# A change to a kernel

A Trainium2 kernel in raw Bass. Each change is traced through the code before it is run; then its result is given, and at the end why.

## The inputs

From the reference program:

~~~python
kernel_name = 'mk_conv_attn_hybrid_d2_conv_nchw512_r4_289ad9'
~~~

The reference program's inputs, by name, type and shape:

~~~text
x: float32 [16, 128, 16, 16]
L0_conv_Wq: float32 [16, 128]
L0_conv_bq: float32 [16]
L0_conv_Wk: float32 [16, 128]
L0_conv_bk: float32 [16]
L0_conv_Wv: float32 [128, 128]
L0_conv_bv: float32 [128]
L0_conv_gamma: float32 [1]
L1_attn_Wq: float32 [128, 128]
L1_attn_Wk: float32 [128, 128]
L1_attn_Wv: float32 [128, 128]
L1_attn_Wo: float32 [128, 128]
L1_ffn_router_w: float32 [128, 8]
L1_ffn_router_b: float32 [8]
L1_ffn_w1: float32 [8, 128, 256]
L1_ffn_b1: float32 [8, 256]
L1_ffn_wg: float32 [8, 256, 256]
L1_ffn_bg: float32 [8, 256]
L1_ffn_wv: float32 [8, 256, 256]
L1_ffn_bv: float32 [8, 256]
L1_ffn_w2: float32 [8, 256, 128]
L1_ffn_b2: float32 [8, 128]
~~~

## The kernel

This version passes the check below. Parts that the changes do not touch are left out, as marked.

~~~python
from contextlib import ExitStack
import concourse.bass as bass
import numpy as np
from concourse import mybir
F32 = mybir.dt.float32
F32R = mybir.dt.float32r
BF16 = mybir.dt.bfloat16
U32 = mybir.dt.uint32
I32 = mybir.dt.int32
ALU = mybir.AluOpType
ACT = mybir.ActivationFunctionType
AX = mybir.AxisListType
B = 16
C = 128
N = 256
P = 128
TPB = N // P
NT = B * TPB
TOK = B * N
KD = 16
H = 8
HD = 16
E = 8
TOP = 2
FF = 256
# ... lines 26 to 30 left out
QROWS = STACK + 3
# ... lines 32 to 34 left out
ROW = C + 2
PAIR = 2 * P
SLOTS = TOK + PAIR
MAXT = TOK // PAIR
# ... lines 39 to 45 stand in the diff
PADS = E + SPARE
FIRST_COLS = (("gavg", P), ("ident", P), ("wkv", C + KD), ("wq", KD), ("bkv", C + KD), ("bq", 1), ("gamma", 1))
LATER_COLS = (("lower", P), ("awq", C), ("awk", C), ("awv", C), ("awo", 2 * C), ("rw", E), ("rb", E),
              ("target", 2 * NT), ("prefer", E), ("first_slot", E), ("step", MAXT), ("upto", E * E),
              ("tile_no", ST), ("powers", 8))
N_FIRST = sum(n for _, n in FIRST_COLS)
N_COLS = N_FIRST + sum(n for _, n in LATER_COLS)
def need(eng, sem, items, per=1, cap=None):
    v = items * per
    if isinstance(v, int):
        if cap is not None:
            v = min(v, cap * per)
        if v <= 0:
            return
    eng.wait_ge(sem, v)
def done(eng, sem, images, per=1, extra=0):
    v = images * per + extra
    if isinstance(v, int):
        v = min(v, B * per)
        if v <= 0:
            return
    eng.wait_ge(sem, v)
def waits_after(eng, met, waits, most=None):
# ... lines 69 to 93 left out
def at_step(t, at):
    return isinstance(t, int) and t == at
def within(j):
    return not isinstance(j, int) or 0 <= j < ST
def pick(t, i, n=1):
    return t[:, bass.ds(i, n), :].rearrange("p a n -> p (a n)")
def steps(eng, step, last):
    for t in range(FIRST):
        step(t, t % 2)
    with eng.Fori(FIRST, LAST - 1, 2) as i:
        for u in range(2):
# ... lines 105 to 114 stand in the diff
    pad.view(np.uint32)[:, :, C + 1] = TOP * TOK + np.arange(PADS * PAIR).reshape(PADS, PAIR)
    tok = NT * row[:, None, None] + np.arange(NT)[None, None, :] + TOK * np.arange(TOP)[None, :, None]
# ... lines 117 to 126 left out
def hybrid_block(nc, x, cols, w1_t, b1, wg, bg, wv, bv2, w2, b2, pad, out):
    ctx = ExitStack()
    with ctx:
        def sb(name, shape, dt=F32):
            return ctx.enter_context(nc.sbuf_tensor(name, shape, dt))
# ... lines 132 to 135 left out
        X = sb("X", [P, B, N])
        T = sb("T", [P, NT, C])
        A = sb("A", [P, E, 2 * FF])
        bias = sb("bias", [P, E, 4])
        w2s = sb("w2s", [P, E, FF // P, C])
        b2s = sb("b2s", [P, E, C])
# ... lines 142 to 144 left out
        ones = sb("ones", [P, P], BF16)
# ... lines 146 to 156 left out
        kvT = [sb(f"kvT{p}", [P, TPB, C + KD]) for p in range(2)]
# ... lines 158 to 175 left out
        oT = [sb(f"oT{p}", [P, 16, 32]) for p in range(2)]
        rden = [sb(f"rden{p}", [P, 16]) for p in range(2)]
        onrm = [sb(f"onrm{p}", [P, 16, 32]) for p in range(2)]
# ... lines 179 to 197 left out
        mask = [sb(f"mask{p}", [P, TPB, E], BF16) for p in range(2)]
        cum = [sb(f"cum{p}", [P, TPB, E], BF16) for p in range(2)]
# ... lines 200 to 203 left out
        bgvr = sb("bgvr", [4 * E, P])
# ... lines 205 to 224 stand in the diff
        prob = sb("prob", [P, H, TPB, N])
        MX = [ps(f"MX{i}", [P, 2, N]) for i in range(2)]
        EX = [ps(f"EX{i}", [P, 2, N]) for i in range(2)]
        PV = ps("PV", [P, 2, N])
        W = [ps(f"W{i}", [P, 512]) for i in range(3)]
        scr = nc.dram_tensor("qk_parts", (B, 6, P, N), BF16, kind="Internal").ap()
        slots = nc.dram_tensor("slots", (E * SLOTS + SPARE * PAIR, ROW), F32, kind="Internal").ap()
        res = nc.dram_tensor("res", (TOP * TOK + PADS * PAIR, C), F32, kind="Internal").ap()
        rows2 = [r[:, 0, :, 0:C] for r in rows]
        at, col = 0, {}
# ... lines 235 to 237 left out
        gavg, ident, wkv, wq, bkv_b = (col[k] for k in ("gavg", "ident", "wkv", "wq", "bkv"))
# ... lines 239 to 244 left out
        slot_step = col["step"]
        upto_c = col["upto"]
        tile_no = col["tile_no"]
        powers = col["powers"]
# ... lines 249 to 257 stand in the diff
        sg = [halves(t) for t in rest]
        gT = [sb(f"gT{p}", [P, FF // P, PAIR]) for p in range(2)]
        yb = [sb(f"yb{p}", [P, 2, C]) for p in range(2)]
# ... lines 261 to 275 stand in the diff
            g_eps g_rstd g_shift idb_ok xn_ok xs_ok kv_mm kv_ok q_mm q_ok vk_mm vk_ok out_mm x1_ok
            t1_mm T_ok bn1 agg1 nm1_ok ve1_ok rs1_ok nb1_ok tn1_ok t2_mm xnT_ok qk_mm hi_ok rest_ok
            mid_ok lo_ok v_mm v_ok vaug_ok parts_st stack_ld mx_mm mx_ok mp0 mr0 mp1 mp2 mT_mm mT_ok
# ... lines 279 to 285 stand in the diff
        s = {n: sem(n) for n in names}
        def pad_slots(eng, experts, pad_ok):
            eng.wait_ge(s["cnt_ok"], 1)
            for e in experts:
                n_e = eng.value_load(cnt_i[0:1, e:e + 1], min_val=0, max_val=TOK)
                eng.dma_start(slots[bass.ds(n_e + e * SLOTS, PAIR), :], pad[e]).then_inc(s[pad_ok], 16)
# ... lines 292 to 296 left out
        def _(sp):
# ... lines 298 to 316 left out
            def step(t, p):
# ... lines 318 to 345 left out
                                 parts[q][:]).then_inc(s["parts_st"], 16)
# ... lines 347 to 366 stand in the diff
                sp.wait_ge(s[f"res_st{lane}"], 32 * len(range(lane, ST, 4)))
            sp.wait_ge(s["xs_ok"], B)
            sp.wait_ge(s["pv_mm"], 2 * B)
# ... lines 370 to 381 left out
        def _(pool):
# ... lines 383 to 398 left out
            def scatter_rows(b, q, n):
                done_after(pool, met, (s["route"], b + 1, ROUTE), (s["copy_ok"], b + 1),
                           (s["tag_ok"], b + 1), (s["gate_ok"], b + 1))
                for k in range(TPB):
# ... lines 403 to 408 stand in the diff
                if live(b):
# ... lines 410 to 441 left out
                    root(b, q, nm1, ve1, rs1, nb1, "nm1_ok", "ve1_ok", "rs1_ok", "nb1_ok", "tn1_ok")
# ... lines 443 to 448 stand in the diff
                pool.tensor_tensor(rs[q][:], ve[q][:], neg_half[:, 0:TPB], ALU.pow).then_inc(s[rs_ok], 1)
                done(pool, s[nm_ok], b + 1)
# ... lines 451 to 462 stand in the diff
            act.dma_start(cs[:, N_FIRST:], cols[:, N_FIRST:]).then_inc(s["c_ld"], 16)
            def head_exp(b, h):
                done(act, s["ex_mm"], b, H, h + 1)
                done(act, s["pv_mm"], b - 1, 2, h // 4 + 1)
                act.activation(prob[:, h, :, :], EX[h % 2][:], ACT.Exp, scale=SCALE).then_inc(s["ex_ok"], 1)
# ... lines 468 to 473 left out
            def norm_plus_x(b, p):
                done(act, s["x1_ok"], b - 1)
                act.activation(xs[p][:], pick(X, b), ACT.Identity, scale=grstd1[:, bass.ds(b, 1)],
                               bias=gshift[:, bass.ds(b, 1)]).then_inc(s["xs_ok"], 1)
            def layer_norm(b, q, rs, nb, tn, nb_ok, tn_ok, used):
                done_after(act, (s["c_ld"], 16), (s[nb_ok], b + 1), (s[used], b - 1))
# ... lines 480 to 485 stand in the diff
# ... lines 486 to 498 left out
                if live(b):
                    done(act, s["vk_mm"], b + 1)
                    done(act, s["out_mm"], b - 1)
                    act.activation(vkz[q][0:KD, :], W[1][0:KD, 0:C], ACT.Copy,
# ... lines 503 to 508 stand in the diff
                b, q = t - 1, o
                if live(b):
                    done(act, s["qk_mm"], b + 1)
                    done(act, s["parts_st"], b - 1, 16)
                    act.copy(part(parts[q], 0), halves(W[0])).then_inc(s["hi_ok"], 1)
# ... lines 514 to 535 left out
                if live(b):
                    done(act, s["v_mm"], b + 1)
                    done(act, s["vaug_ok"], b - RING + 1)
                    act.copy(pick(vring, b % RING), W[2][:, 0:N]).then_inc(s["v_ok"], 1)
                b, q = t - 6, p
                if live(b):
                    done(act, s["route"], b, ROUTE, 1)
# ... lines 543 to 548 stand in the diff
                b, q = t, p
                if live(b):
                    done(act, s["t1_mm"], b + 1)
                    act.copy(pick(T, TPB * b, TPB), W[2][:, 0:N]).then_inc(s["T_ok"], 1)
# ... lines 553 to 569 left out
                if live(b):
# ... lines 571 to 610 stand in the diff
        @block.vector
        def _(dve):
# ... lines 613 to 641 left out
            def group_scales(lo, hi, again):
# ... lines 643 to 646 left out
                dve.tensor_scalar(grstd1[:, v], grstd[:, v], 1.0, None, ALU.add).then_inc(s["g_shift"], 1)
# ... lines 648 to 651 left out
# ... lines 652 to 657 stand in the diff
                return v.broadcast_to([P, v.shape[1], n])
            def along(v, k):
                return v.rearrange("p (o n) -> p o n", o=1).broadcast_to([P, k, v.shape[1]])
# ... lines 661 to 710 left out
            def send_to_slots(b, q):
# ... lines 712 to 715 left out
                for c in range(2):
                    dve.tensor_tensor(pickd[q][:, c], onehot[q][:, c], slot[q][:], ALU.mult).then_inc(s["route"], 1)
                rows_sent(dve, b - 2, q)
                done(dve, s["route"], b, ROUTE, ROUTE - 1)
                with nc.allow_low_precision(reason="slots are whole numbers, summed in float32"):
# ... lines 721 to 726 stand in the diff
                done(dve, s["mx_mm"], b, H, c + 1)
                if c == 0:
                    done(dve, s["mp2"], b - 1)
                dve.tensor_reduce(mneg[p][:, 2 * pair:2 * pair + 2, k], MX[c % 2][:], AX.X, ALU.max,
                                  negate=True).then_inc(s["mx_ok"], 1)
            def stats(b, q, st, ag, ve, nm, ready, bn, agg, ve_ok, nm_ok, used, route):
# ... lines 733 to 742 left out
                dve.tensor_scalar(nm[q][:], ag[q][:, :, 0], -1.0, None, ALU.mult).then_inc(s[nm_ok], 1)
            def step(t, p):
                o = 1 - p
                m = live(t - 3)
                def row_maxima(*cs):
# ... lines 748 to 753 stand in the diff
# ... lines 754 to 759 left out
                if live(b):
                    done(dve, s["pv_mm"], b + 1, 2)
                    done(dve, s["onrm_ok"], b - 1)
                    dve.transpose(oT[q][:].rearrange("p a r -> p (a r)"),
                                  PV[:].rearrange("p a n -> p (a n)")).then_inc(s["oT_ok"], 1)
                    done(dve, s["oT_ok"], b + 1)
# ... lines 766 to 771 stand in the diff
                    done(dve, s["onrm_ok"], b + 1)
# ... lines 773 to 778 stand in the diff
# ... lines 779 to 792 left out
                def maximum(c):
                    next(route, None)
# ... lines 795 to 800 stand in the diff
# ... lines 801 to 803 left out
                    dve.tensor_tensor(x1[q][:], W[1][:, 0:N], xs[q][:], ALU.add).then_inc(s["x1_ok"], 1)
# ... lines 805 to 822 left out
                if at_step(t, 1):
# ... lines 824 to 831 stand in the diff
                    dve.wait_ge(s["bgvT_ok"], 1)
                if folds(t):
# ... lines 834 to 895 stand in the diff
                v = slice(g * (NT // 8), (g + 1) * (NT // 8))
                dve.tensor_tensor(y0[:, v, :], y0[:, v, :], y1[:, v, :], ALU.add).then_inc(s["sum"], 1)
        @block.tensor
        def _(pe):
# ... lines 900 to 933 left out
            def weigh(b, q, g):
# ... lines 935 to 938 left out
                for k in range(TPB):
                    for j in range(4):
                        mm = pe.matmul(PV[32 * j:32 * j + 32, g, :], vaug[q][:, k, 4 * g + j, :],
                                       prob[:, 4 * g + j, k, :], start=(k == 0), stop=(k == TPB - 1))
# ... lines 943 to 948 stand in the diff
# ... lines 949 to 973 left out
                if live(b):
# ... lines 975 to 977 left out
                    pe.matmul(W[2][:, 0:TPB * E], tri[:], mask[q][:].rearrange("p k e -> p (k e)"),
# ... lines 979 to 984 stand in the diff
# ... lines 985 to 1001 left out
                if live(b):
# ... lines 1003 to 1005 left out
                    done(pe, s["route"], t - 7, ROUTE, ROUTE - 3)
# ... lines 1007 to 1012 stand in the diff
                    pe.matmul(W[0][:, 0:N], awq, xnT[q][:], start=True, stop=True)
                    pe.matmul(W[0][:, N:2 * N], awk, xnT[q][:], start=True, stop=True).then_inc(s["qk_mm"], 1)
# ... lines 1015 to 1021 left out
                if live(b):
# ... lines 1023 to 1026 left out
                    for k in range(TPB):
# ... lines 1028 to 1033 stand in the diff
                    done(pe, s["q_ok"], t + 1)
# ... lines 1035 to 1042 left out
                if live(b):
# ... lines 1044 to 1046 left out
                    pe.matmul(W[1][:, 0:N], vkz[q][:], qz[q][:], start=True, stop=True).then_inc(s["out_mm"], 1)
                exps(1)
# ... lines 1049 to 1054 stand in the diff
                    for k in range(TPB):
# ... lines 1056 to 1083 left out
                if folds(t):
                    done(pe, s["t2_ok"], t - 4)
                    done(pe, s["rest_ok"], t)
                    for n in range(4):
                        for k in range(FF // P):
# ... lines 1089 to 1137 stand in the diff
                for k in range(4):
# ... lines 1139 to 1177 left out
~~~

## The check

Each version is built for the chip and then run in the instruction-level simulator with its race detector on. The run must end, and the outputs must be finite and agree with the reference within bounds. A version can fail by a data race, a semaphore race, a deadlock, NaN or inf, wrong values, a read of memory that it has not written, or a refusal by the build. The simulator fills memory that was never written with NaN and refuses most reads of bytes that still belong to an earlier tile.

## Change 1, to the kernel above

~~~diff
--- before.py
+++ after.py
@@ -39,7 +39,14 @@
 ST = 39
 assert ST >= (TOP * TOK + E * (PAIR - 1)) // PAIR
 LANES = 12
-WORDS = -(-ST // 8)
+EARLY = 16
+SEEN = 12
+assert EARLY <= -(-(TOP * SEEN * N - E * (PAIR - 1)) // PAIR) and EARLY % 8 == 0
+LATE = ST - EARLY
+EARLY_WORDS = EARLY // 8
+WORDS = -(-LATE // 8)
+TAB_STEP = SEEN + 7
+RES_STEP = {0: 20, 1: 20, 2: 21, 3: 21, 4: 21, 5: 21, 6: 21}
 ROUTE = 22
 GN_FIRST = 4
 SPARE = ST - TOP * TOK // PAIR
@@ -105,10 +112,17 @@
             step(i + u, u)
     for t in range(LAST, last):
         step(t, t % 2)
-def expert_words(eng, packed):
-    return [eng.value_load(packed[0:1, g:g + 1], min_val=0, max_val=E ** 8 - 1) for g in range(WORDS)]
+def expert_words(eng, packed, n):
+    return [eng.value_load(packed[0:1, g:g + 1], min_val=0, max_val=E ** 8 - 1) for g in range(n)]
 def expert_of(eng, words, j):
-    return eng.snap((words[j // 8] // E ** (j % 8)) % E)
+    g = j // 8 if j < EARLY else EARLY_WORDS + (j - EARLY) // 8
+    return eng.snap((words[g] // E ** (j % 8)) % E)
+def tile_banks(MX, EX, PV, W, j):
+    early = j < EARLY
+    gate = EX[j % 2][:]
+    val = MX[1][:] if early or j % 2 == 1 else W[0][:].rearrange("p (a n) -> p a n", a=2)
+    y = PV[:].rearrange("p a n -> p (a n)") if early else W[1 + j % 2][:]
+    return gate, val, y[:, 0:2 * C].rearrange("p (k c) -> p k c", c=C)
 def constants():
     row = np.arange(P)
     pad = np.zeros((PADS, PAIR, ROW), np.float32)
@@ -205,20 +219,41 @@
         bgvT = sb("bgvT", [P, 4 * E])
         w1s = sb("w1s", [P, FF // P, C])
         wgv = sb("wgv", [P, FF // P, 2 * FF])
+        e_cend = sb("e_cend", [P, E], BF16)
+        e_cnt = sb("e_cnt", [P, E])
+        e_cmp = sb("e_cmp", [P, E, MAXT])
+        e_full = sb("e_full", [P, E])
+        e_upto = sb("e_upto", [P, E, E])
+        e_ends = sb("e_ends", [P, E])
+        e_past = sb("e_past", [P, EARLY, E])
+        e_pastn = sb("e_pastn", [P, EARLY, E])
+        e_te = sb("e_te", [P, EARLY])
+        e_tstart = sb("e_tstart", [P, EARLY])
+        e_toff = sb("e_toff", [P, EARLY])
+        e_toff2 = sb("e_toff2", [P, EARLY])
+        e_te8 = sb("e_te8", [P, EARLY_WORDS, 8])
+        e_packed = sb("e_packed", [P, EARLY_WORDS], I32)
+        e_table = sb("e_table", [P, EARLY], I32)
+        e_start = sb("e_start", [P, E])
+        e_upper = sb("e_upper", [P, E])
+        taken = sb("taken", [P, E + 1])
+        step_of = sb("step_of", [P, E])
+        left = sb("left", [P, E])
+        shift = sb("shift", [P, E])
         cend = sb("cend", [P, E], BF16)
         cnt = sb("cnt", [P, E])
         cnt_i = sb("cnt_i", [P, E], I32)
         tiles_e = sb("tiles_e", [P, E])
         upto = sb("upto", [P, E, E])
         ends = sb("ends", [P, E])
-        te = sb("te", [P, ST])
-        tstart = sb("tstart", [P, ST])
-        toff = sb("toff", [P, ST])
-        toff2 = sb("toff2", [P, ST])
+        te = sb("te", [P, LATE])
+        tstart = sb("tstart", [P, LATE])
+        toff = sb("toff", [P, LATE])
+        toff2 = sb("toff2", [P, LATE])
         te1 = sb("te1", [P, WORDS * 8])
         te8 = sb("te8", [P, WORDS, 8])
         packed = sb("packed", [P, WORDS], I32)
-        table_b = sb("table_b", [P, ST], I32)
+        table_b = sb("table_b", [P, LATE], I32)
         qst = sb("qst", [P, RING, H * N], BF16)
         kst = sb("kst", [P, RING, H * N], BF16)
         vring = sb("vring", [P, RING, TPB * C])
@@ -249,9 +284,9 @@
         bgv = bgvT[:].rearrange("p (n e k) -> p e n k", n=2, e=E)
         def pair_of_rows(t, flat):
             return t[:].rearrange(flat)[:, 0:2 * ROW].rearrange("p (k c) -> p k c", c=ROW)
-        xt = ([pair_of_rows(t, "p k n -> p (k n)") for t in kvT] + [pair_of_rows(t, "p a r -> p (a r)") for t in oT]
-              + [pair_of_rows(t, "p a r -> p (a r)") for t in onrm]
-              + [sb(f"xt{p}", [P, 2, ROW])[:] for p in range(LANES - 6)])
+        xt = ([sb(f"xt{p}", [P, 2, ROW])[:] for p in range(LANES - 6)]
+              + [pair_of_rows(t, "p k n -> p (k n)") for t in kvT] + [pair_of_rows(t, "p a r -> p (a r)") for t in oT]
+              + [pair_of_rows(t, "p a r -> p (a r)") for t in onrm])
         target = [t[:, :, C + 1:C + 2].bitcast(U32) for t in xt]
         xT = [sb(f"xT{p}", [P, PAIR]) for p in range(2)]
         Ae = [sb(f"Ae{p}", [P, 2 * FF]) for p in range(2)]
@@ -261,15 +296,14 @@
         ys = [sb(f"ys{p}", [P, 2, C]) for p in range(4)]
         y0 = X[:].rearrange("p b n -> p (b n)").rearrange("p (t c) -> p t c", c=C)
         spare = prob[:].rearrange("p h k n -> p (h k n)")
-        past = spare[:, 0:ST * E].rearrange("p (j e) -> p j e", e=E)
-        pastn = spare[:, ST * E:2 * ST * E].rearrange("p (j e) -> p j e", e=E)
+        past = spare[:, 0:LATE * E].rearrange("p (j e) -> p j e", e=E)
+        pastn = spare[:, ST * E:ST * E + LATE * E].rearrange("p (j e) -> p j e", e=E)
         cmp_ = spare[:, 2 * ST * E:2 * ST * E + E * MAXT].rearrange("p (e j) -> p e j", e=E)
         y1 = prob[:].rearrange("p h k n -> p (h k n)").rearrange("p (t c) -> p t c", c=C)
         banks = [t[:].rearrange("p a n -> p (a n)") for t in (*MX, *EX)] + [
             PV[:].rearrange("p a n -> p (a n)"), W[0][:], W[1][:], W[2][:]]
-        gate_b = [t[:] for t in EX]
-        val_b = [PV[:], W[0][:].rearrange("p (a n) -> p a n", a=2)]
-        y_b = [W[1 + p][:, 0:2 * C].rearrange("p (k c) -> p k c", c=C) for p in range(2)]
+        def tile_psum(j):
+            return tile_banks(MX, EX, PV, W, j)
         fin = [t[:].rearrange("p r n -> p (r n)").bitcast(F32)[:, 0:B // 2 * N].rearrange("p (b n) -> p b n", n=N)
                for t in (qst, kst)]
         names = """x_ld0 x_ld1 x_ld2 x_ld3 f_ld c_ld z_pool z_dve g_bn g_ag g_sq g_m2 g_mm g_all g_sqm g_var
@@ -279,7 +313,7 @@
             mrow_ld ex_mm ex_ok pv_mm oT_ok rden_ok onrm_ok ao_ok wo_mm t2_ok bn2 agg2 nm2_ok ve2_ok
             rs2_ok nb2_ok tn2_ok t3_mm x2T_ok rt_mm lg_ok z_cum ones_ok w_ld fold_ld bgv_ld bgvT_mm bgvT_ok
             fold_mm A_ok fbias_mm bias_ok route lexp_ok rank_mm copy_ok tag_ok gate_ok
-            row_st0 row_st1 cend_ok cnt_mm cnt_ok tab tab_ok pad_st pad2_st slot_ld0 slot_ld1
+            row_st0 row_st1 e_cend_ok e_cnt_mm e_cnt_ok e_tab e_tab_ok taken_ok cend_ok cnt_mm cnt_ok tab tab_ok pad_st slot_ld0 slot_ld1
             slot_ld2 slot_ld3 slot_ld4 slot_ld5 slot_ld6 slot_ld7 slot_ld8 slot_ld9 slot_ld10 slot_ld11 xT_mm xT_ok Ae_ok gate_mm val_mm sg_ok gT_ok
             y_mm yb_ok ys_ok b2_ld res_st0 res_st1 res_st2 res_st3 sum fin_mm fin_ok out_st
             y_ld0 y_ld1 y_ld2 y_ld3""".split()
@@ -347,20 +381,26 @@
                 if folds(t) and folds(t + 1):
                     load_expert(t + 1)
             steps(sp, step, B + 5)
-            pad_slots(sp, range(E // 2), "pad_st")
+            sp.wait_ge(s["e_tab_ok"], 2)
             sp.wait_ge(s["vk_mm"], B)
-            sp.wait_ge(s["pad_st"], 16 * (E // 2 + 1))
-            sp.wait_ge(s["pad2_st"], 16 * (E // 2))
             for p in range(2):
-                sp.wait_ge(s[f"row_st{p}"], 16 * 4 * B // 2)
-            sp.wait_ge(s["tab_ok"], 2)
-            sp.wait_ge(s["onrm_ok"], B)
-            sp.wait_ge(s["ao_ok"], B)
+                sp.wait_ge(s[f"row_st{p}"], 16 * 4 * SEEN // 2)
             for j in range(ST):
+                if j == 8:
+                    sp.wait_ge(s["onrm_ok"], B)
+                    sp.wait_ge(s["ao_ok"], B)
+                if j == LANES:
+                    pad_slots(sp, range(E), "pad_st")
+                if j == EARLY:
+                    sp.wait_ge(s["pad_st"], 16 * (E + 1))
+                    for p in range(2):
+                        sp.wait_ge(s[f"row_st{p}"], 16 * 4 * B // 2)
+                    sp.wait_ge(s["tab_ok"], 2)
                 if j >= LANES:
                     i = j - LANES
                     sp.wait_ge(s[f"res_st{i % 4}"], 32 * (i // 4 + 1))
-                first = sp.value_load(table_b[0:1, j:j + 1], min_val=0, max_val=E * SLOTS + (SPARE - 1) * PAIR)
+                at = e_table[0:1, j:j + 1] if j < EARLY else table_b[0:1, j - EARLY:j - EARLY + 1]
+                first = sp.value_load(at, min_val=0, max_val=E * SLOTS + (SPARE - 1) * PAIR)
                 sp.dma_start(xt[j % LANES], slots[bass.ds(first, PAIR), :].rearrange("(p k) c -> p k c", k=2)
                              ).then_inc(s[f"slot_ld{j % LANES}"], 16)
             for lane in range(4):
@@ -403,6 +443,12 @@
                     pool.indirect_dma_start(
                         out=slots, out_offset=bass.IndirectOffsetOnAxis(ap=dest[q][:, n, k:k + 1], axis=0),
                         in_=rows[q][:, n, k, :], in_offset=None).then_inc(s[f"row_st{q}"], 16)
+            def res_rows(j):
+                for k in range(2):
+                    pool.wait_ge(s["ys_ok"], 2 * j + k + 1)
+                    pool.indirect_dma_start(
+                        out=res, out_offset=bass.IndirectOffsetOnAxis(ap=target[j % LANES][:, k, :], axis=0),
+                        in_=ys[j % 4][:, k, :], in_offset=None).then_inc(s[f"res_st{j % 4}"], 16)
             def step(t, p):
                 o = 1 - p
                 b, q = t - 5, o
@@ -443,6 +489,9 @@
                 b, q = t - 5, o
                 if live(b):
                     root(b, q, nm2, ve2, rs2, nb2, "nm2_ok", "ve2_ok", "rs2_ok", "nb2_ok", "tn2_ok")
+                for j in range(ST):
+                    if at_step(t, RES_STEP.get(j)):
+                        res_rows(j)
             def root(b, q, nm, ve, rs, nb, nm_ok, ve_ok, rs_ok, nb_ok, used):
                 done(pool, s[used], b - 1, TPB)
                 done(pool, s[ve_ok], b + 1)
@@ -451,12 +500,8 @@
                 done(pool, s[rs_ok], b + 1)
                 pool.tensor_tensor(nb[q][:], nm[q][:], rs[q][:], ALU.mult).then_inc(s[nb_ok], 1)
             steps(pool, step, B + 7)
-            for j in range(ST):
-                for k in range(2):
-                    pool.wait_ge(s["ys_ok"], 2 * j + k + 1)
-                    pool.indirect_dma_start(
-                        out=res, out_offset=bass.IndirectOffsetOnAxis(ap=target[j % LANES][:, k, :], axis=0),
-                        in_=ys[j % 4][:, k, :], in_offset=None).then_inc(s[f"res_st{j % 4}"], 16)
+            for j in range(len(RES_STEP), ST):
+                res_rows(j)
         @block.scalar
         def _(act):
             act.dma_start(cs[:, 0:N_FIRST], cols[:, 0:N_FIRST]).then_inc(s["f_ld"], 16)
@@ -480,6 +525,40 @@
                 for k in range(TPB):
                     act.activation(tn[:, k, :], pick(T, TPB * b + k), ACT.Identity, scale=rs[q][:, k:k + 1],
                                    bias=nb[q][:, k:k + 1]).then_inc(s[tn_ok], 1)
+            words = []
+            def tile_inputs(i):
+                if within(i):
+                    act.wait_ge(s["xT_mm"], i + 1)
+                    need(act, s["val_mm"], i - 1)
+                    act.copy(xT[i % 2][:], MX[0][:, 0, :]).then_inc(s["xT_ok"], 1)
+            def tile_gates(j):
+                if within(j):
+                    q = j % 2
+                    e = expert_of(act, words, j)
+                    need(act, s["gT_ok"], j - 1, 2)
+                    act.wait_ge(s["gate_mm"], j + 1)
+                    for k in range(2):
+                        act.activation(sg[q][:, k, :], tile_psum(j)[0][:, k, :], ACT.Silu,
+                                       bias=bias[:, bass.ds(e, 1), k:k + 1].rearrange("p o n -> p (o n)")
+                                       ).then_inc(s["sg_ok"], 1)
+            def tile_rows(i):
+                if within(i):
+                    if i >= 4:
+                        act.wait_ge(s[f"res_st{i % 4}"], 32 * (i // 4))
+                    act.wait_ge(s["yb_ok"], i + 1)
+                    for k in range(2):
+                        act.activation(ys[i % 4][:, k, :], yb[i % 2][:, k, :], ACT.Copy,
+                                       scale=xt[i % LANES][:, k, C:C + 1]).then_inc(s["ys_ok"], 1)
+            def tile(j):
+                if j not in (EARLY - 2, EARLY - 1):
+                    tile_inputs(j + 2)
+                tile_gates(j)
+                tile_rows(j - 1)
+                if j == EARLY - 2:
+                    act.wait_ge(s["tab_ok"], 2)
+                    words.extend(expert_words(act, packed, WORDS))
+                if j in (EARLY - 2, EARLY - 1):
+                    tile_inputs(j + 2)
             def step(t, p):
                 o = 1 - p
                 e = live(t - 4)
@@ -503,6 +582,8 @@
                                    scale=gamma_c).then_inc(s["vk_ok"], 1)
                 b, q = t - 6, p
                 if live(b):
+                    if at_step(t, 21):
+                        tile(3)
                     done(act, s["t3_mm"], b + 1)
                     done(act, s["rt_mm"], b - 1)
                     act.copy(x2T[q][:], W[2][:, 0:N]).then_inc(s["x2T_ok"], 1)
@@ -543,6 +624,14 @@
                     for k in range(TPB):
                         act.activation(lexp[q][:, k, :], lg[q][:, k, :], ACT.Exp,
                                        bias=lneg[q][:, k, :]).then_inc(s["lexp_ok"], 1)
+                if at_step(t, 20):
+                    act.wait_ge(s["e_tab_ok"], 2)
+                    words.extend(expert_words(act, e_packed, EARLY_WORDS))
+                    for j in range(3):
+                        tile(j)
+                if at_step(t, 21):
+                    for j in range(4, 9):
+                        tile(j)
                 if e:
                     for h in range(3):
                         head_exp(t - 4, h)
@@ -571,40 +660,19 @@
                     done(act, s["mT_mm"], b + 1)
                     done(act, s["mrow_ld"], b - 1, 48)
                     act.copy(mrow[q][:], W[2][0:3 * H * TPB, 0:P // 2].bitcast(BF16)).then_inc(s["mT_ok"], 1)
+                if at_step(t, 19):
+                    act.wait_ge(s["lo_ok"], B)
+                    act.wait_ge(s["bias_ok"], E)
+                    tile(-2)
+                    tile(-1)
             act.wait_ge(s["f_ld"], 16)
             act.wait_ge(s["c_ld"], 16)
             act.wait_ge(s["g_shift"], 2)
             norm_x(0, 0)
             norm_plus_x(0, 0)
             steps(act, step, B + 6)
-            pad_slots(act, range(E // 2, E), "pad2_st")
-            act.wait_ge(s["tab_ok"], 2)
-            words = expert_words(act, packed)
-            act.wait_ge(s["lo_ok"], B)
-            act.wait_ge(s["bias_ok"], E)
-            for j in range(-2, ST + 1):
-                i, q = j + 2, j % 2
-                if within(i):
-                    need(act, s["xT_mm"], i + 1)
-                    need(act, s["val_mm"], i - 1)
-                    act.copy(xT[q][:], MX[q][:, 0, :]).then_inc(s["xT_ok"], 1)
-                i, q = j, j % 2
-                if within(i):
-                    e = expert_of(act, words, i)
-                    need(act, s["gT_ok"], i - 1, 2)
-                    act.wait_ge(s["gate_mm"], i + 1)
-                    for k in range(2):
-                        act.activation(sg[q][:, k, :], gate_b[q][:, k, :], ACT.Silu,
-                                       bias=bias[:, bass.ds(e, 1), k:k + 1].rearrange("p o n -> p (o n)")
-                                       ).then_inc(s["sg_ok"], 1)
-                i, q = j - 1, (j - 1) % 2
-                if within(i):
-                    if i >= 4:
-                        act.wait_ge(s[f"res_st{i % 4}"], 32 * (i // 4))
-                    act.wait_ge(s["yb_ok"], i + 1)
-                    for k in range(2):
-                        act.activation(ys[i % 4][:, k, :], yb[q][:, k, :], ACT.Copy,
-                                       scale=xt[i % LANES][:, k, C:C + 1]).then_inc(s["ys_ok"], 1)
+            for j in range(9, ST + 1):
+                tile(j)
             for n, bank in enumerate(banks):
                 act.wait_ge(s["fin_mm"], n + 1)
                 act.copy(pick(fin[n // 4], 2 * (n % 4), 2), bank).then_inc(s["fin_ok"], 1)
@@ -652,6 +720,7 @@
             dve.tensor_copy(idb[:], ident).then_inc(s["idb_ok"], 1)
             group_scales(0, GN_FIRST, 0)
             dve.wait_ge(s["c_ld"], 16)
+            dve.wait_ge(s["b2_ld"], 16)
             dve.tensor_copy(tri[:], col["lower"]).then_inc(s["idb_ok"], 1)
             dve.wait_ge(s["z_cum"], 2)
             def over(v, n):
@@ -721,6 +790,69 @@
                     dve.tensor_reduce(dest[q][:].rearrange("p c k -> p (c k)"),
                                       pickd[q][:].rearrange("p c k e -> p (c k) e"), AX.X,
                                       ALU.add).then_inc(s["route"], 1)
+            words = []
+            def tile_weights(i):
+                if within(i):
+                    need(dve, s["val_mm"], i - 1)
+                    dve.tensor_copy(Ae[i % 2][:], pick(A, expert_of(dve, words, i))).then_inc(s["Ae_ok"], 1)
+            def tile_products(j):
+                if within(j):
+                    q = j % 2
+                    e = expert_of(dve, words, j)
+                    need(dve, s["y_mm"], j - 1)
+                    dve.wait_ge(s["val_mm"], j + 1)
+                    for k in range(2):
+                        dve.wait_ge(s["sg_ok"], 2 * j + k + 1)
+                        dve.scalar_tensor_tensor(gT[q][:, k, :], tile_psum(j)[1][:, k, :],
+                                                 bias[:, bass.ds(e, 1), 2 + k:3 + k].rearrange("p o n -> p (o n)"),
+                                                 sg[q][:, k, :], ALU.add, ALU.mult).then_inc(s["gT_ok"], 1)
+            def tile_rows(i):
+                if within(i):
+                    e = expert_of(dve, words, i)
+                    need(dve, s["ys_ok"], i - 1, 2)
+                    dve.wait_ge(s["y_mm"], i + 1)
+                    dve.tensor_tensor(yb[i % 2][:], tile_psum(i)[2], b2s[:, bass.ds(e, 1), :].broadcast_to([P, 2, C]),
+                                      ALU.add).then_inc(s["yb_ok"], 1)
+            def tile(j):
+                if j not in (EARLY - 2, EARLY - 1):
+                    tile_weights(j + 2)
+                tile_products(j)
+                tile_rows(j - 1)
+                if j == EARLY - 2:
+                    words.extend(expert_words(dve, packed, WORDS))
+                if j in (EARLY - 2, EARLY - 1):
+                    tile_weights(j + 2)
+            def table_of_full_tiles():
+                n_tab = [0]
+                def tab(ins):
+                    n_tab[0] += 1
+                    ins.then_inc(s["e_tab"], 1)
+                    dve.wait_ge(s["e_tab"], n_tab[0])
+                tab(dve.tensor_reduce(e_full[:], e_cmp[:], AX.X, ALU.add))
+                tab(dve.tensor_tensor(e_upto[:], along(e_full[:], E), upto_c.rearrange("p (a b) -> p a b", a=E),
+                                      ALU.mult))
+                tab(dve.tensor_reduce(e_ends[:], e_upto[:], AX.X, ALU.add))
+                tab(dve.tensor_tensor(e_past[:], tile_no[:, 0:EARLY].rearrange("p (j o) -> p j o", o=1)
+                                      .broadcast_to([P, EARLY, E]), along(e_ends[:], EARLY), ALU.is_ge))
+                tab(dve.tensor_reduce(e_te[:], e_past[:], AX.X, ALU.add))
+                tab(dve.tensor_tensor(e_pastn[:], e_past[:], along(e_full[:], EARLY), ALU.mult))
+                tab(dve.tensor_reduce(e_tstart[:], e_pastn[:], AX.X, ALU.add))
+                tab(dve.tensor_tensor(e_toff[:], tile_no[:, 0:EARLY], e_tstart[:], ALU.subtract))
+                tab(dve.tensor_scalar(e_toff2[:], e_toff[:], float(PAIR), None, ALU.mult))
+                dve.scalar_tensor_tensor(e_table[:], e_te[:], float(SLOTS), e_toff2[:], ALU.mult,
+                                         ALU.add).then_inc(s["e_tab_ok"], 1)
+                tab(dve.tensor_tensor(e_te8[:], e_te[:].rearrange("p (g u) -> p g u", u=8), along(powers, EARLY_WORDS),
+                                      ALU.mult))
+                with nc.allow_low_precision(reason="whole numbers below 2 ** 24, summed in float32"):
+                    dve.tensor_reduce(e_packed[:], e_te8[:], AX.X, ALU.add).then_inc(s["e_tab_ok"], 1)
+                tab(dve.tensor_tensor(e_start[:], e_ends[:], e_full[:], ALU.subtract))
+                tab(dve.tensor_scalar(e_upper[:], e_ends[:], float(EARLY), None, ALU.min))
+                tab(dve.memset(taken[:, E:E + 1], 0.0))
+                tab(dve.scalar_tensor_tensor(taken[:, 0:E], e_start[:], float(EARLY), e_upper[:], ALU.min,
+                                             ALU.subtract))
+                dve.tensor_tensor(step_of[:], taken[:, 0:E], taken[:, 1:E + 1], ALU.subtract).then_inc(s["taken_ok"], 1)
+                dve.wait_ge(s["e_tab_ok"], 2)
+                words.extend(expert_words(dve, e_packed, EARLY_WORDS))
             met = (s["x_ld0"], 16)
             def row_max(b, p, c):
                 k, pair = c // 4, c % 4
@@ -748,6 +880,10 @@
                     if m:
                         for c in cs:
                             row_max(t - 3, o, c)
+                if at_step(t, SEEN + 6):
+                    done(dve, s["route"], SEEN - 1, ROUTE, ROUTE - 4)
+                    dve.tensor_tensor(e_cend[:], cum[(SEEN - 1) % 2][:, 1], mask[(SEEN - 1) % 2][:, 1],
+                                      ALU.add).then_inc(s["e_cend_ok"], 1)
                 row_maxima(0)
                 b, q = t, p
                 if live(b):
@@ -766,6 +902,8 @@
                     dve.reciprocal(rden[q][:], oT[q][:, :, HD]).then_inc(s["rden_ok"], 1)
                 if live(t - 7):
                     send_to_slots(t - 7, o)
+                if at_step(t, 21):
+                    tile(3)
                 row_maxima(1, 2)
                 b, q = t - 5, o
                 if live(b):
@@ -773,6 +911,15 @@
                     done(dve, s["wo_mm"], b - 1)
                     dve.transpose(ao[q][:].rearrange("p a n -> p (a n)"),
                                   onrm[q][:].rearrange("p a r -> p (a r)")).then_inc(s["ao_ok"], 1)
+                if at_step(t, SEEN + 6):
+                    dve.wait_ge(s["e_cnt_mm"], 1)
+                    dve.tensor_scalar(e_cnt[:], W[0][:, 0:E], 1.0 - PAIR, None, ALU.add).then_inc(s["e_cnt_ok"], 1)
+                    dve.wait_ge(s["e_cnt_ok"], 1)
+                    dve.tensor_tensor(e_cmp[:], e_cnt[:].rearrange("p (e o) -> p e o", o=1).broadcast_to([P, E, MAXT]),
+                                      along(slot_step, E), ALU.is_gt).then_inc(s["e_cnt_ok"], 1)
+                if at_step(t, SEEN + 7):
+                    dve.wait_ge(s["e_cnt_ok"], 2)
+                    table_of_full_tiles()
                 if at_step(t, 2):
                     group_variance(GN_FIRST, B, 1)
                 b, q = t - 1, o
@@ -795,6 +942,13 @@
                     row_maxima(c)
                     next(route, None)
                 next(route, None)
+                if at_step(t, 20):
+                    tile(0)
+                if at_step(t, 21):
+                    for j in range(4, 9):
+                        tile(j)
+                        for _ in range(5):
+                            next(route, None)
                 row_maxima(3, 4)
                 b, q = t, p
                 if live(b):
@@ -824,8 +978,16 @@
                     channel_moments(GN_FIRST, B, 1)
                 if at_step(t, 2):
                     group_scales(GN_FIRST, B, 1)
+                if at_step(t, 20):
+                    tile(1)
+                    for _ in range(5):
+                        next(route, None)
+                    tile(2)
                 for _ in route:
                     pass
+                if at_step(t, 19):
+                    tile(-2)
+                    tile(-1)
                 if at_step(t, 0):
                     dve.wait_ge(s["bgvT_mm"], 1)
                     dve.tensor_copy(bgvT[:], MX[1][:, 0, 0:4 * E]).then_inc(s["bgvT_ok"], 1)
@@ -834,62 +996,49 @@
                     need(dve, s["fbias_mm"], t + 1)
                     dve.tensor_tensor(bias[:, t, :].rearrange("p (n k) -> p n k", n=2),
                                       W[0][:, 0:4].rearrange("p (n k) -> p n k", n=2), bgv[:, t], ALU.add).then_inc(s["bias_ok"], 1)
+                if at_step(t, 21):
+                    done(dve, s["route"], B - 1, ROUTE, ROUTE - 4)
+                    dve.tensor_tensor(cend[:], cum[1][:, 1], mask[1][:, 1], ALU.add).then_inc(s["cend_ok"], 1)
             steps(dve, step, B + 7)
             n_tab = [0]
             def tab(ins):
                 n_tab[0] += 1
                 ins.then_inc(s["tab"], 1)
                 dve.wait_ge(s["tab"], n_tab[0])
-            dve.tensor_tensor(cend[:], cum[1][:, 1], mask[1][:, 1], ALU.add).then_inc(s["cend_ok"], 1)
             dve.wait_ge(s["cnt_mm"], 1)
             dve.wait_ge(s["pv_mm"], 2 * B)
             tab(dve.tensor_copy(cnt[:], W[0][:, 0:E]))
             dve.tensor_copy(cnt_i[:], cnt[:]).then_inc(s["cnt_ok"], 1)
+            tile(9)
             tab(dve.tensor_tensor(cmp_, cnt[:].rearrange("p (e o) -> p e o", o=1).broadcast_to([P, E, MAXT]),
                                   along(slot_step, E), ALU.is_gt))
             tab(dve.tensor_reduce(tiles_e[:], cmp_, AX.X, ALU.add))
-            tab(dve.tensor_tensor(upto[:], along(tiles_e[:], E), upto_c.rearrange("p (a b) -> p a b", a=E),
-                                  ALU.mult))
+            dve.wait_ge(s["taken_ok"], 1)
+            tab(dve.tensor_tensor(left[:], tiles_e[:], taken[:, 0:E], ALU.add))
+            tile(10)
+            tab(dve.tensor_tensor(upto[:], along(left[:], E), upto_c.rearrange("p (a b) -> p a b", a=E), ALU.mult))
+            tab(dve.tensor_tensor(shift[:], left[:], step_of[:], ALU.subtract))
             tab(dve.tensor_reduce(ends[:], upto[:], AX.X, ALU.add))
-            tab(dve.tensor_tensor(past, tile_no.rearrange("p (j o) -> p j o", o=1).broadcast_to([P, ST, E]),
-                                  along(ends[:], ST), ALU.is_ge))
+            tab(dve.tensor_tensor(past, tile_no[:, 0:LATE].rearrange("p (j o) -> p j o", o=1)
+                                  .broadcast_to([P, LATE, E]), along(ends[:], LATE), ALU.is_ge))
             tab(dve.tensor_reduce(te[:], past, AX.X, ALU.add))
-            tab(dve.tensor_tensor(pastn, past, along(tiles_e[:], ST), ALU.mult))
+            tile(11)
+            tab(dve.tensor_tensor(pastn, past, along(shift[:], LATE), ALU.mult))
             tab(dve.tensor_reduce(tstart[:], pastn, AX.X, ALU.add))
-            tab(dve.tensor_tensor(toff[:], tile_no, tstart[:], ALU.subtract))
+            tab(dve.scalar_tensor_tensor(toff[:], tile_no[:, 0:LATE], taken[:, 0:1], tstart[:], ALU.subtract,
+                                         ALU.subtract))
             tab(dve.tensor_scalar(toff2[:], toff[:], float(PAIR), None, ALU.mult))
             dve.scalar_tensor_tensor(table_b[:], te[:], float(SLOTS), toff2[:], ALU.mult,
                                      ALU.add).then_inc(s["tab_ok"], 1)
+            tile(12)
             tab(dve.memset(te1[:], 0.0))
-            tab(dve.tensor_scalar(te1[:, 0:ST], te[:], float(E - 1), None, ALU.min))
+            tab(dve.tensor_scalar(te1[:, 0:LATE], te[:], float(E - 1), None, ALU.min))
             tab(dve.tensor_tensor(te8[:], te1[:].rearrange("p (g u) -> p g u", u=8), along(powers, WORDS), ALU.mult))
             with nc.allow_low_precision(reason="whole numbers below 2 ** 24, summed in float32"):
                 dve.tensor_reduce(packed[:], te8[:], AX.X, ALU.add).then_inc(s["tab_ok"], 1)
             dve.wait_ge(s["tab_ok"], 2)
-            words = expert_words(dve, packed)
-            dve.wait_ge(s["b2_ld"], 16)
-            for j in range(-2, ST + 1):
-                i, q = j + 2, j % 2
-                if within(i):
-                    need(dve, s["val_mm"], i - 1)
-                    dve.tensor_copy(Ae[q][:], pick(A, expert_of(dve, words, i))).then_inc(s["Ae_ok"], 1)
-                i, q = j, j % 2
-                if within(i):
-                    e = expert_of(dve, words, i)
-                    need(dve, s["y_mm"], i - 1)
-                    dve.wait_ge(s["val_mm"], i + 1)
-                    for k in range(2):
-                        dve.wait_ge(s["sg_ok"], 2 * i + k + 1)
-                        dve.scalar_tensor_tensor(gT[q][:, k, :], val_b[q][:, k, :],
-                                                 bias[:, bass.ds(e, 1), 2 + k:3 + k].rearrange("p o n -> p (o n)"),
-                                                 sg[q][:, k, :], ALU.add, ALU.mult).then_inc(s["gT_ok"], 1)
-                i, q = j - 1, (j - 1) % 2
-                if within(i):
-                    e = expert_of(dve, words, i)
-                    need(dve, s["ys_ok"], i - 1, 2)
-                    dve.wait_ge(s["y_mm"], i + 1)
-                    dve.tensor_tensor(yb[q][:], y_b[q], b2s[:, bass.ds(e, 1), :].broadcast_to([P, 2, C]),
-                                      ALU.add).then_inc(s["yb_ok"], 1)
+            for j in range(13, ST + 1):
+                tile(j)
             for g in range(8):
                 if g % 2 == 0:
                     dve.wait_ge(s[f"y_ld{g // 2}"], 32)
@@ -943,6 +1092,50 @@
                 mm.then_inc(s["pv_mm"], 1)
             def folded(ok, t, per=1):
                 need(pe, ok, t if isinstance(t, int) else E, per, E)
+            words = []
+            def tile_inputs(i):
+                if within(i):
+                    pe.wait_ge(s[f"slot_ld{i % LANES}"], 16 * (i // LANES + 1))
+                    need(pe, s["xT_ok"], i)
+                    for k in range(2):
+                        mm = pe.transpose(MX[0][:, 0, k * P:(k + 1) * P], xt[i % LANES][:, k, 0:C], ident)
+                    mm.then_inc(s["xT_mm"], 1)
+            def tile_blocks(j):
+                if within(j):
+                    q = j % 2
+                    need(pe, s["sg_ok"], j - 1, 2)
+                    pe.wait_ge(s["Ae_ok"], j + 1)
+                    pe.wait_ge(s["xT_ok"], j + 1)
+                    gate, val, _ = tile_psum(j)
+                    for n in range(4):
+                        if n == 2:
+                            need(pe, s["gT_ok"], j if j < EARLY else j - 1, 2)
+                        mm = pe.matmul((gate, val)[n // 2][:, n % 2, :], Ae[q][:, n * P:(n + 1) * P], xT[q][:],
+                                       start=True, stop=True)
+                        if n % 2 == 1:
+                            mm.then_inc(s[("gate_mm", "val_mm")[n // 2]], 1)
+            def tile_rows(i):
+                if within(i):
+                    q = i % 2
+                    e = expert_of(pe, words, i)
+                    need(pe, s["yb_ok"], i if i < EARLY else i - 1)
+                    pe.wait_ge(s["gT_ok"], 2 * i + 2)
+                    for u in range(2):
+                        for k in range(FF // P):
+                            mm = pe.matmul(tile_psum(i)[2][:, u, :], gT[q][:, k, u * P:(u + 1) * P],
+                                           w2s[:, bass.ds(e, 1), k, :].rearrange("p o c -> p (o c)"),
+                                           start=(k == 0), stop=(k == FF // P - 1))
+                    mm.then_inc(s["y_mm"], 1)
+            def tile(j):
+                if j not in (EARLY - 2, EARLY - 1):
+                    tile_inputs(j + 2)
+                tile_blocks(j)
+                tile_rows(j - 1)
+                if j == EARLY - 2:
+                    pe.wait_ge(s["tab_ok"], 2)
+                    words.extend(expert_words(pe, packed, WORDS))
+                if j in (EARLY - 2, EARLY - 1):
+                    tile_inputs(j + 2)
             def step(t, p):
                 o = 1 - p
                 def maxima(*cs):
@@ -979,6 +1172,15 @@
                               start=True, stop=False)
                     pe.matmul(W[2][:, 0:TPB * E], ones[:], cum[q][:].rearrange("p k e -> p (k e)"),
                               start=False, stop=True).then_inc(s["rank_mm"], 1)
+                if at_step(t, SEEN + 6):
+                    pe.wait_ge(s["e_cend_ok"], 1)
+                    done(pe, s["t2_ok"], t - 5)
+                    pe.matmul(W[0][:, 0:E], ones[:], e_cend[:], start=True, stop=True).then_inc(s["e_cnt_mm"], 1)
+                if at_step(t, B + 6):
+                    pe.wait_ge(s["cend_ok"], 1)
+                    pe.wait_ge(s["t2_ok"], B)
+                    pe.matmul(W[0][:, 0:E], ones[:], cend[:], start=True, stop=True).then_inc(s["cnt_mm"], 1)
+                    tile(9)
                 if at_step(t, 2):
                     group_means(GN_FIRST, B, 1)
                 b, q = t - 1, o
@@ -1007,6 +1209,8 @@
                     for k in range(TPB):
                         mm = pe.transpose(W[2][:, k * P:(k + 1) * P], rows2[q][:, k, :], ident)
                     mm.then_inc(s["t3_mm"], 1)
+                if at_step(t, 21):
+                    tile(3)
                 b, q = t - 1, o
                 if live(b):
                     done(pe, s["xnT_ok"], b + 1)
@@ -1028,6 +1232,14 @@
                         mm = pe.matmul(W[1][:, k * E:(k + 1) * E], x2T[q][:, k * P:(k + 1) * P], rw,
                                        start=True, stop=True)
                     mm.then_inc(s["rt_mm"], 1)
+                if at_step(t, 20):
+                    pe.wait_ge(s["w_ld"], 16)
+                    pe.wait_ge(s["e_tab_ok"], 2)
+                    words.extend(expert_words(pe, e_packed, EARLY_WORDS))
+                    tile(0)
+                if at_step(t, 21):
+                    for j in range(4, 9):
+                        tile(j)
                 maxima(3)
                 b, q = t - 1, o
                 if live(b):
@@ -1049,6 +1261,8 @@
                 maxima(5)
                 b, q = t - 5, o
                 if live(b):
+                    if at_step(t, SEEN + 6):
+                        pe.wait_ge(s["e_cnt_ok"], 1)
                     done(pe, s["ao_ok"], b + 1)
                     done(pe, s["rest_ok"], t)
                     done(pe, s["t2_ok"], b)
@@ -1089,49 +1303,20 @@
                             mm = pe.matmul(W[0][:, n:n + 1], wgv[:, k, n * P:(n + 1) * P], b1c[:, t, k:k + 1],
                                            start=(k == 0), stop=(k == FF // P - 1))
                     mm.then_inc(s["fbias_mm"], 1)
+                if at_step(t, 19):
+                    done(pe, s["mx_ok"], B, H)
+                    tile(-2)
+                    tile(-1)
+                if at_step(t, 20):
+                    tile(1)
+                    tile(2)
             steps(pe, step, B + 7)
-            pe.wait_ge(s["cend_ok"], 1)
-            pe.wait_ge(s["t2_ok"], B)
-            pe.matmul(W[0][:, 0:E], ones[:], cend[:], start=True, stop=True).then_inc(s["cnt_mm"], 1)
-            pe.wait_ge(s["tab_ok"], 2)
-            pe.wait_ge(s["w_ld"], 16)
-            pe.wait_ge(s["bias_ok"], E)
-            words = expert_words(pe, packed)
-            for j in range(-2, ST + 1):
-                i, q = j + 2, j % 2
-                if within(i):
-                    pe.wait_ge(s[f"slot_ld{i % LANES}"], 16 * (i // LANES + 1))
-                    need(pe, s["xT_ok"], i - 1)
-                    for k in range(2):
-                        mm = pe.transpose(MX[q][:, 0, k * P:(k + 1) * P], xt[i % LANES][:, k, 0:C], ident)
-                    mm.then_inc(s["xT_mm"], 1)
-                i, q = j, j % 2
-                if within(i):
-                    need(pe, s["sg_ok"], i - 1, 2)
-                    pe.wait_ge(s["Ae_ok"], i + 1)
-                    pe.wait_ge(s["xT_ok"], i + 1)
-                    for n in range(4):
-                        if n == 2:
-                            need(pe, s["gT_ok"], i - 1, 2)
-                        o = (gate_b, val_b)[n // 2][q][:, n % 2, :]
-                        f = slice(n * P, (n + 1) * P)
-                        mm = pe.matmul(o, Ae[q][:, f], xT[q][:], start=True, stop=True)
-                        if n % 2 == 1:
-                            mm.then_inc(s[("gate_mm", "val_mm")[n // 2]], 1)
-                i, q = j - 1, (j - 1) % 2
-                if within(i):
-                    e = expert_of(pe, words, i)
-                    need(pe, s["yb_ok"], i - 1)
-                    pe.wait_ge(s["gT_ok"], 2 * i + 2)
-                    for u in range(2):
-                        for k in range(FF // P):
-                            mm = pe.matmul(y_b[q][:, u, :], gT[q][:, k, u * P:(u + 1) * P],
-                                           w2s[:, bass.ds(e, 1), k, :].rearrange("p o c -> p (o c)"),
-                                           start=(k == 0), stop=(k == FF // P - 1))
-                    mm.then_inc(s["y_mm"], 1)
-            free = ((s["xT_ok"], ST), (s["sg_ok"], 2 * ST), (s["gT_ok"], 2 * ST), (s["yb_ok"], ST))
+            for j in range(10, ST + 1):
+                tile(j)
+            free = ((s["xT_ok"], ST), (s["gT_ok"], 2 * ST), (s["sg_ok"], 2 * ST), (s["sg_ok"], 2 * ST),
+                    (s["yb_ok"], EARLY), (s["gT_ok"], 2 * ST), (s["yb_ok"], ST), (s["yb_ok"], ST))
             for n, bank in enumerate(banks):
-                pe.wait_ge(*free[n // 2])
+                pe.wait_ge(*free[n])
                 if n == 3:
                     for lane in range(4):
                         pe.wait_ge(s[f"res_st{lane}"], 32 * len(range(lane, ST, 4)))
~~~

### Trace

1. Hunks in order.
 - Constants: EARLY 16, SEEN 12, LATE 23, WORDS 3, RES_STEP. `expert_of` indexes two word sets. `tile_banks` chooses gate EX[j%2], val MX[1] or W[0], y PV or W[1+j%2].
 - New `e_*` SBUF, `taken`, `step_of`, `left`, `shift`; `te..table_b` shrink to LATE. `xt` puts six own buffers first, then the kvT, oT, onrm aliases.
 - `past`/`pastn` resized. Semaphores: six added, `pad2_st` dropped.
 - SP: staged waits, loads from `e_table` then `table_b`, all pads on SP at j = 12.
 - Pool: `res_rows` for tiles 0-6 inside steps 20 and 21.
 - Act, DVE, PE: tiles -2..9 moved into steps 19-22. DVE waits `b2_ld` early. Early count on W[0] at step 18, early table at 19, `cend` at 21, final count at PE step 22. `free` becomes per bank.

2. Are there 16 full tiles? (6144 - 8·255)/256 = 16.03, so at least 17 after rounding up. `e_cnt` = count - 255, and `is_gt` against multiples of 256 gives floor(count/256), taking `step` as in the old ceiling use. So `e_te` is at most 7 for j < 16, and packed words stay below 8^8.

3. Late table. `taken[e]` = min(start,16) - min(end,16), minus the tiles used. `left` = tiles + taken is never negative, since full tiles never exceed final tiles. For expert e, the sum of `shift` below e is the sum of `left` minus (taken[0] - taken[e]). Then `toff` = j - taken[0] - that sum = j - Σleft - taken[e], which adds the tiles already used. For e = 8, taken[8] = 0 by the memset, so spare offsets are j - Σleft; Σleft ≥ 32 - 16 = 16 and j ≤ 22, at most 6 with SPARE 7. Word index for j = 38 is 2 + 22//8 = 4, the last of five. Correct.

4. Is `e_cend` taken from image 11 in time? It waits for 11·22 + 18 = 260 at the start of step 18. `send_to_slots(11)` runs later that step; its two products and last reduce, plus the slot step that PE's ROUTE-3 wait names, are the remaining four. So 260 is met in step 17. The old `cend` used `cum[1]`, `mask[1]` for image 15; 11 % 2 is also 1, and image 13 overwrites them only in step 19.

5. W[0] at step 18. PE waits `e_cend_ok` and `t2_ok` 13, the same count `done(pe, s["t2_ok"], b)` with b = 13 needs, so image 12 has been read. DVE waits `e_cnt_mm`, reads W[0], raises `e_cnt_ok`; PE waits for it before the output projection of image 13. Does DVE block PE before the matmul? DVE's `e_cend` heads its step, and its wait follows `row_maxima(0)` and `(1, 2)`; the PE lines around those maxima are partly left out, but no printed wait there needs the count. The rank matmul ahead must be image t-7, because `send_to_slots(t-7)` consumes it. Closed.

6. Does SP wait on a mixture of scatters? It waits `row_st` ≥ 16·4·6 = 384, images 0-11 by parity. DMA completions may mix when two are in flight, as the Trainium skill's DMA page warns. But `rows_sent(dve, b - 2, q)` stands in `send_to_slots` before the last reductions into `dest`, so image 12 cannot be scattered before image 10 has landed. 384 has one meaning. Later scatters write ranks at or above the 12-image counts; early tiles read ranks below them. Pads begin at the final count, above early rows.

7. `xt` aliases. Lanes 0-5 are own buffers. Lanes 6, 7 are kvT, covered by `vk_mm` B. Lanes 8-11 are oT and onrm, and at j == 8 SP waits `onrm_ok` B and `ao_ok` B. The wait stands exactly where the first alias needs it.

8. Banks. MX[0]: PE waits all `mx_ok` at step 19, then `xT_ok` i per transpose, right for one bank. Val, j < 16: `gT_ok` 2j, so MX[1] has been read. j = 16 uses W[0], whose count was copied before `tile(9)` on DVE. j = 17 returns to MX[1] with `gT_ok` 32, tile 15 read. j = 18: 34, tile 16 read. Y: PV waits `yb_ok` i; i = 18 in W[1] waits 17, tile 16 read. Gate EX[j%2]: `sg_ok` 2(j-1). First EX use, step 20: `xT_ok` 1 follows Act's last `head_exp`, and ACT is strict FIFO by the Trainium skill's PSUM page. First PV use waits `gT_ok` 2, which follows DVE's PV transpose. `free` matches the last reader of each bank.

9. Step 19 and 20 progress. PE `tile(-2)` needs slot_ld0; SP issues it after its step 20. SP's body is left out; the printed work of Act and DVE after tile(-2) offers nothing live for it. Act tile(0): `val_mm` 1 for input 2 comes from PE tile(0), which needs only Ae_ok 1 and xT_ok 1. DVE tile(0) takes sg_ok 1, 2 from Act, after Act's `lexp`, which wants the first route increment; one `next(route)` call precedes tile(0). PE then does the image 15 projection from `ao_ok`, already issued, and tiles 1, 2 at its step's end. DVE tile(1) and (2) follow stats of image 15, fed by that projection. No printed cycle.

10. Step 21. PE t3 needs image 14's slot and Act's normalised rows of image 15; both precede tile(3). Act runs tile(3) before the x2T copy, and PE runs it after t3 and before rt, so the order agrees. Tiles 4-8: Act tile 8 writes row 7 after `res_st3` 32, tile 3 on Pool at step 21. Pool's tile 6 needs ys_ok 14, from Act tile(7). Pool's earlier scatter of image 14 needs `send_to_slots(14)`, before DVE tile(3); its copy, tag and gate producers are left out.

11. Pads and end. SP issues loads 0-11 without `cnt_ok`. DVE gives `cnt_ok` before tile(9), whose PE half needs input 11 only. Input 12 then needs the pads issued and res_st0 32, available from step 20. SP at 16 waits tab_ok 2, which DVE raises after tile(12); that needs inputs to 14 only. All three engines defer inputs 16 and 17 to the ends of tiles 14 and 15, in the same order. `pad_st` 16·9 is eight experts plus the existing extra one.

12. Dropped waits. The `bias_ok` E wait before the tiles leaves PE, whose tiles read no bias; Act keeps it, and DVE reads bias behind Act's `sg_ok`. `lo_ok` B still precedes `sg`, which aliases `rest`. `w_ld` precedes w2s reads. `b2_ld` is now waited at DVE's start; its issue is left out, so a load issued late would hang, but nothing printed shows one. `past` in prob still follows `pv_mm` 2B. In-step table reads wait on `e_cnt_ok`, `e_tab` or `e_tab_ok`; `taken_ok` precedes `left` and `shift`.

13. Build. New operands are SBUF with one PSUM input at most; no GPSIMD access to PSUM. SBUF growth is about 3 KiB and small; the total cannot be formed. Semaphores grow by five.

14. No fault is found. The riskiest access is the SP read of `slots` while later images scatter, closed by `rows_sent(dve, b - 2, q)` with the 384 wait. Residual risk is a cycle through left-out lines. Forecast: it passes.

Verdict before the run: it passes the check (chance of passing: 77 in 100).

### Result

The version passed the check. It also gave the right result on a Trainium2 chip.

## Why change 1 passed

A near version failed with a data race:

~~~text
RaceCondition: Single-core race (core 0)
READ(cum1) without proper synchronization with prior op WRITE(cum1) which is DVE instruction #742, but this READ is only synchronized with DVE instructions through #741.
Prior Instruction I-5751 : DVE TensorTensor wait:S[route]>=259 out=[dt.bfloat16@cum1_set+8:[[16, 128], [1, 8]]] in=[dt.bfloat16@cum1_set:[[16, 128], [1, 8]], dt.bfloat16@mask1_set:[[16, 128], [1, 8]]] op=AluOpType.add  update:S[route]++1
Current Instruction I-5754 : DVE TensorTensor out=[dt.bfloat16@e_cend_set:[[8, 128], [1, 8]]] in=[dt.bfloat16@cum1_set+8:[[16, 128], [1, 8]], dt.bfloat16@mask1_set+8:[[16, 128], [1, 8]]] op=AluOpType.add  update:S[e_cend_ok]++1
~~~

From that version to this one:

~~~diff
--- before.py
+++ after.py
@@ -882,4 +882,5 @@
                             row_max(t - 3, o, c)
                 if at_step(t, SEEN + 6):
+                    done(dve, s["route"], SEEN - 1, ROUTE, ROUTE - 4)
                     dve.tensor_tensor(e_cend[:], cum[(SEEN - 1) % 2][:, 1], mask[(SEEN - 1) % 2][:, 1],
                                       ALU.add).then_inc(s["e_cend_ok"], 1)
@@ -997,4 +998,5 @@
                                       W[0][:, 0:4].rearrange("p (n k) -> p n k", n=2), bgv[:, t], ALU.add).then_inc(s["bias_ok"], 1)
                 if at_step(t, 21):
+                    done(dve, s["route"], B - 1, ROUTE, ROUTE - 4)
                     dve.tensor_tensor(cend[:], cum[1][:, 1], mask[1][:, 1], ALU.add).then_inc(s["cend_ok"], 1)
             steps(dve, step, B + 7)
~~~

The easiest break was the early read of `cum[(SEEN - 1) % 2][:, 1]` into `e_cend`. DVE itself writes those bytes. It writes image 11's at the end of step 17, and step 18 reads them at its head. Previously `cend` was computed once, after the last step. By then `send_to_slots` for image 15 had made DVE wait `done(dve, s["route"], b, ROUTE, ROUTE - 1)`, 15·22+21 = 351. Moved earlier, each read precedes that wait.

The new `done(dve, s["route"], SEEN - 1, ROUTE, ROUTE - 4)` asks for 11·22+18 = 260. The message fits exactly: I-5751 waits 259, writes the second half of `cum1`, and its increment makes 260. I-5754 reads that half, with no wait, synchronized only through DVE #741, one short of writer #742.

The twin line asks for 15·22+18 = 348 before `cend`, which now follows the last write in step 21. Only the first pair is named; a second race without it was not run.

The deciding rule comes from the message and the Trainium skill's VectorE page: the DRAIN does not make a same-engine read-after-write safe. That page adds that one intervening DVE op removed the stale read. The ids do not show whether one lay between, so the near version's effect on a chip is not known (not run).

The trace in hindsight. Step 4 decided it. It computed 260 and left exactly four later increments for `send_to_slots`, so 260 is the `cum` write. It never said that without the wait this is an unsafe same-engine read, and it passed over the twin 348.

Steps 13, 1 and 9 hold a false detail. Step 13: "SBUF growth is about 3 KiB"; the new tensors add 2,492 bytes per partition, and the shrunken tables give back 456, so the net is 2,036. Step 1: only PE runs `tile(9)` inside the steps, at step 22; Act and DVE run it after their steps, and only their tiles -2 to 8 moved in. Step 9: PE `tile(0)` does not need "only Ae_ok 1 and xT_ok 1", because it first runs `tile_inputs(2)`, which waits `slot_ld2` and `xT_ok` 2; Act raises that count in `tile(-1)`, so no cycle follows from it.

Steps 5, 9, 10 and 12 rested partly on left-out lines. The pass settles the doubts about a cycle in steps 19 to 22 and about `b2_ld` being issued too late. Step 14 named the `slots` read as riskiest; the near run shows the `cum` read needed its own wait.

To carry over. When a read is moved earlier on the same VectorE queue, find which wait used to stand between it and the write, and count whether the new place still has a wait reaching that write's own increment.
